# A change to a kernel

A Trainium2 kernel in raw Bass. Each change is traced through the code before it is run; then its result is given, and at the end why.

## The inputs

The reference program's inputs, by name, type and shape:

~~~text
x: float32 [2, 2048, 512]
cond_8: float32 [2, 8]
L0_cond_weight: float32 [8, 512, 512]
L0_cond_mask: float32 [512, 512]
L0_cond_bias: float32 [512]
L0_ffn_w_gate: float32 [2048, 512]
L0_ffn_w_up: float32 [2048, 512]
L0_ffn_w_down: float32 [512, 2048]
~~~

## The kernel

This version passes the check below. Parts that the changes do not touch are left out, as marked.

~~~python
from contextlib import ExitStack
import concourse.bass as bass
from concourse import mybir
F32 = mybir.dt.float32
BF16 = mybir.dt.bfloat16
F16 = mybir.dt.float16
ALU = mybir.AluOpType
ACT = mybir.ActivationFunctionType
AX = mybir.AxisListType
P = 128
BATCH, SEQ, HID, INNER, G = 2, 2048, 512, 2048, 8
TILES = BATCH * SEQ // P
HALF = TILES // BATCH
KH = HID // P
CH = INNER // 512
# ... lines 16 to 21 left out
XSLOTS = 8
LATE = TILES - 2
# ... lines 24 to 31 left out
ROUND = 12582912.0
QMAX = 127.0
FLOOR = 1e-5
GATE, UP, MIX = 4, 0, 6
GA, GB, LAST = (4, 6, 0), (5, 7, 3), (6, 7, UP)
DOWN, UDOWN = 2, 3
GFIRST = 3
GROUPS = HALF - GFIRST
GSTEP = 2 * GFIRST
USTEP = 10
# ... lines 42 to 45 left out
NB = HID // 2
# ... lines 47 to 58 left out
KB = KI // 2
QBUF = 4
LOOP = range(3, 7)
def build(nc, xT, x, y_col, wcond, mask, bias, w_gate, w_up, w_down, out):
    with ExitStack() as ctx:
        def sb(name, shape, dt):
            return ctx.enter_context(nc.sbuf_tensor(name, shape, dt))
        def sem(name):
            return ctx.enter_context(nc.semaphore(name))
        tern_gate = sb("tern_gate", [P, CH, KH, 512], F16)
        tern_up = sb("tern_up", [P, CH, KH, 512], F16)
# ... lines 70 to 81 left out
        prod = area[:, 0:4096].rearrange("p (b n) -> p b n", b=2)
        qsum = area[:, 4096:6144].bitcast(F16).rearrange("p (i k n) -> p i k n", i=4, k=KB)
        q2 = area[:, 6144:7168].bitcast(F16)
# ... lines 85 to 95 left out
        ushared = post[:, 3584:4096]
# ... lines 97 to 101 left out
        bias_sb = sb("bias_sb", [P, HID], F32)
# ... lines 103 to 122 left out
        p_scale = sb("p_scale", [P, 2], F32)
# ... lines 124 to 130 left out
        ps = ctx.enter_context(nc.psum_tensor("ps", [P, 8, 512], F32))
        s_small = sem("s_small")
        s_bias = sem("s_bias")
        s_mask = [[sem(f"s_mask{b}_{k}") for k in range(KH)] for b in range(BATCH)]
        s_wc = [[sem(f"s_wc{k}_{i}") for i in range(4)] for k in range(KH)]
# ... lines 136 to 138 left out
        s_q2T = [sem(f"s_q2T{i}") for i in range(2)]
# ... lines 140 to 180 left out
        prod_ready = sem("prod_ready")
        part_ready = sem("part_ready")
        p_col = sem("p_col")
# ... lines 184 to 186 left out
        even_rounded = sem("even_rounded")
# ... lines 188 to 190 left out
        up_half_psum = sem("up_half_psum")
# ... lines 192 to 197 left out
        gc22_done = [sem(f"gc22_done{q}") for q in range(3)]
        gsilu_ready = [sem(f"gsilu_ready{q}") for q in range(2)]
# ... lines 200 to 210 left out
        q2_ready = [sem(f"q2_ready{i}") for i in range(2)]
        down_psum = sem("down_psum")
        result_ready = sem("result_ready")
# ... lines 214 to 220 stand in the diff
                   tern_down[:, :].rearrange("p (a k) n -> p a (k n)", a=PIECES).bitcast(BF16)]
        terns = [tern_gate[:, :].rearrange("p c k n -> p c (k n)"), tern_up[:, :].rearrange("p c k n -> p c (k n)"),
                 tern_down[:, :].rearrange("p (a k) n -> p a (k n)", a=PIECES)]
# ... lines 224 to 227 left out
        def _(sp):
# ... lines 229 to 254 left out
            sp.dma_start(bias_sb[:, :], bias.partition_broadcast(P)).then_inc(s_bias, 16)
# ... lines 256 to 269 left out
            sp.wait_ge(mix_psum, 2 * KH)
# ... lines 271 to 300 left out
            def transpose_q2(t):
                if t >= QBUF:
                    sp.wait_ge(down_psum, 7 * ((t - QBUF) // 2 + 1))
                for half in range(2):
                    sp.wait_ge(q2_ready[half], t + 1)
                    sp.dma_start_transpose(q2T[:, t % QBUF, KB * half:KB * half + KB, :],
                                           q2[:, 1024 * half:1024 * half + 1024]).then_inc(s_q2T[half], 16)
            def store(t):
                par = t % 2
                sp.wait_ge(result_ready, t + 1)
                sp.dma_start(out[t], result[:, par]).then_inc(s_store[par], 16)
                if t + 2 < LATE:
                    sp.dma_start(x_res[:, par], x[t + 2]).then_inc(s_xres[par], 16)
# ... lines 314 to 323 stand in the diff
                if s == 4:
                    for q in range(QSLOTS):
                        sp.wait_ge(s_qT[q], 16 * (TILES // QSLOTS))
                    for i in range(2):
                        sp.dma_start(x_tail[:, i], x[LATE + i]).then_inc(s_xtail, 16)
            transpose_q2(TILES - 1)
            store(LATE - 2)
            sp.wait_ge(last_ready, 1)
            sp.dma_start(out[LATE], h_sb[:, 0]).then_inc(s_last, 16)
            for half in range(2):
                cut = slice(NB * half, NB * half + NB)
                sp.wait_ge(last_ready, 2 + half)
                sp.dma_start(out[LATE + 1][:, cut], h_sb[:, 1, cut]).then_inc(s_last, 16)
# ... lines 337 to 340 left out
        def _(pool):
# ... lines 342 to 346 left out
            def combine_gate(q):
                combos, done = gcombo[q], gcombo_ready[q]
                pool.wait_ge(tern_done, PIECES)
                pool.wait_ge(cond_psum, LATE - 2 if q == 0 else LATE)
# ... lines 351 to 359 left out
            def combine_cond(b):
# ... lines 361 to 363 left out
                pool.wait_ge((w_bot0_ready, w_bot1_ready)[b], KH)
# ... lines 365 to 370 left out
            def apply_mask(k):
                pool.wait_ge(half_merged, 2 * k + 2)
                pool.wait_ge(s_mask[1][k], 16)
                nc.gpsimd.tensor_tensor(w_bot[:, 1, k], w_bot[:, 1, k], mask_sb[:, 1, k], ALU.mult).then_inc(w_bot1_ready, 1)
# ... lines 375 to 425 left out
            def unit_of(t):
                pool.wait_ge(p_col, 3 * t + 1)
                nc.gpsimd.tensor_scalar(out_unit[:, t:t + 1], p_max[:, t % 2:t % 2 + 1], up_step[:, t:t + 1], w_mean[:, 2:3],
                                        ALU.mult, ALU.mult).then_inc(unit_done, 1)
            def finish_first(j):
# ... lines 431 to 433 left out
                nc.gpsimd.tensor_tensor(result[:, 0], result[:, 0], x_res[:, 0], ALU.add).then_inc(result_ready, 1)
            def scale_c22(j):
                pool.wait_ge(c22_done, j + 1)
                nc.gpsimd.tensor_scalar(result[:, 1, NB:HID], result[:, 1, NB:HID], out_unit[:, 2 * j + 1:2 * j + 2], 1.0,
                                        ALU.mult, ALU.mult).then_inc(c22_scaled, 1)
            def finish_second(j):
# ... lines 440 to 442 left out
                nc.gpsimd.tensor_tensor(result[:, 1], result[:, 1], x_res[:, 1], ALU.add).then_inc(result_ready, 1)
            def add_tiles(g, i):
                t0, t1, b = GSTEP + 2 * g, GSTEP + 2 * g + 1, g % 2
                a11, a12, a21, a22 = qT[:, t0, 0:2], qT[:, t0, 2:4], qT[:, t1, 0:2], qT[:, t1, 2:4]
                if i == 0:
                    if g == 0:
                        pool.wait_ge(cond_psum, TILES)
                        for q in range(QSLOTS):
                            pool.wait_ge(s_qT[q], 16 * ((LATE - 1 - q) // QSLOTS + 1))
                    if g == GROUPS - 1:
                        for q in range(QSLOTS):
                            pool.wait_ge(s_qT[q], 16 * (TILES // QSLOTS))
# ... lines 455 to 461 left out
                in0, in1, op = ((a21, a22, ALU.add), (gsum[:, b, 0], a11, ALU.subtract), (a11, a21, ALU.subtract),
                                (a12, gsum[:, b, 1], ALU.subtract))[i]
                nc.gpsimd.tensor_tensor(gsum[:, b, i], in0, in1, op).then_inc(gsum_ready, 1)
            def combine_up(k):
                b11, b12, b21, b22 = tern_up[:, 0, k], tern_up[:, 2, k], tern_up[:, 0, 2 + k], tern_up[:, 2, 2 + k]
                if k == 0:
                    pool.wait_ge(prod_ready, 4 * GSTEP)
# ... lines 469 to 478 left out
                pool.wait_ge(down_psum, 7 * j - 2)
                nc.gpsimd.tensor_tensor(qsum[:, 3], q2T[:, b0, KB:KI], qsum[:, 1], ALU.subtract).then_inc(sum3_ready, 1)
            def second_sum(j):
# ... lines 482 to 505 stand in the diff
            for t in range(USTEP - 1):
                if t % 2 == 0:
                    if GSTEP - 2 <= t:
# ... lines 509 to 521 left out
                    combine_up(t - GSTEP)
                unit_of(t)
                if t == 1:
                    combine_gate(1)
# ... lines 526 to 534 stand in the diff
                finish_second((t - 5) // 2)
                unit_of(t)
                second_sum((t - 3) // 2)
                if t + 1 < TILES - 2:
                    add_tiles((t - GSTEP + 3) // 2, 0)
                    add_tiles((t - GSTEP + 3) // 2, 1)
# ... lines 541 to 548 stand in the diff
            finish_first(PAIRS - 1)
            scale_c22(PAIRS - 1)
            finish_second(PAIRS - 1)
        @block.scalar
        def _(act):
            def abs_sum_piece(m, a):
                act.wait_ge(s_raw[m][a], 16)
                if m == 2 and a == 0:
                    act.wait_ge(w_bot1_ready, KH)
# ... lines 558 to 560 left out
            def cond_convert(t):
# ... lines 562 to 564 left out
                nc.scalar.activation(q_sb[:, q], h_sb[:, slot], ACT.Copy, bias=-ROUND).then_inc(q_ready, 1)
            def cond_round(t):
                slot = t % HSLOTS
                act.wait_ge(h_col, 3 * t + 3)
                nc.scalar.activation(h_sb[:, slot], h_sb[:, slot], ACT.Copy, bias=ROUND, scale=h_inv[:, slot:slot + 1]
# ... lines 570 to 572 left out
            def seed_bias(r):
# ... lines 574 to 578 left out
                nc.scalar.activation(ps[:, pair_banks(r)[1], 0:NB], bias_sb[:, 0:NB], ACT.Copy).then_inc(cond_seeded, 1)
            def copy_first(r):
# ... lines 581 to 584 left out
                nc.scalar.activation(ps[:, b0, 0:NB], ps[:, b1, 0:NB], ACT.Copy).then_inc(cond_copied, 1)
            def scale_down(a):
                act.wait_ge(mean_step, 9)
                nc.scalar.activation(raws[2][:, a], raws[2][:, a], ACT.Copy, bias=ROUND, scale=w_inv[:, 2:3]).then_inc(scaled_down, 1)
            def pair_round(r, i):
# ... lines 590 to 592 left out
                nc.scalar.activation(h_sb[:, t % HSLOTS], ps[:, pair_banks(r)[i]], ACT.Copy, bias=ROUND, scale=h_inv[:, c:c + 1]
# ... lines 594 to 600 left out
            def silu_chunk(s, i):
# ... lines 602 to 605 left out
                if n >= 2:
                    act.wait_ge(prod_ready, n - 1)
                bank = (GATE, GATE + 1)[i % 2] if s < GSTEP - 1 else GB[i % 2]
                nc.scalar.activation(silu[:, n % 2], ps[:, bank], ACT.Silu, scale=unit_column(s)).then_inc(silu_ready, 1)
            def copy_gshared(g, q):
                act.wait_ge(group_psum[q], 7 * g + 1)
                if g > 0:
                    act.wait_ge(gc22_done[q], g)
                nc.scalar.activation(gshared[:, q], ps[:, GA[q]], ACT.Copy).then_inc(gshared_copied[q], 1)
            def copy_ushared(n):
                act.wait_ge(group_psum[2], 7 * n + 1)
                if n > 0:
                    act.wait_ge(gc22_done[2], n)
# ... lines 619 to 625 stand in the diff
                if g == 0:
                    act.wait_ge(silu_ready, 4 * GSTEP)
                nc.scalar.activation(ps[:, GB[q]], ps[:, GA[q]], ACT.Copy).then_inc(gseed_copied[q], 1)
            def silu_block(g, q, i):
# ... lines 630 to 634 left out
                else:
                    act.wait_ge(gc22_done[q], g + 1)
                if g > 0 or i >= 2:
                    act.wait_ge(prod_ready, 4 * s + q + (-3, -1, 1, 3)[i])
                source = (ps[:, GB[q]], ps[:, GB[q]], ps[:, GA[q]], gc22[:, q])[i]
                nc.scalar.activation(gsilu[:, q, i % 2], source, ACT.Silu, scale=unit_column(s + i // 2)
                                     ).then_inc(gsilu_ready[q], 1)
            def round_tile(t, par):
# ... lines 643 to 652 stand in the diff
                else:
                    act.wait_ge(last_rounded, half + 1)
                if t > 0:
                    act.wait_ge(s_q2T[half], 16 * t)
                nc.scalar.activation(q2[:, 1024 * half:1024 * half + 1024], prod[:, par, 1024 * half:1024 * half + 1024],
                                     ACT.Copy, bias=-ROUND).then_inc(q2_ready[half], 1)
            def copy_shared(j):
# ... lines 660 to 662 left out
                bank, cut = down_places(j)[1]
                nc.scalar.activation(shared, ps[:, bank, cut], ACT.Copy).then_inc(shared_copied, 1)
            def copy_seed(j):
                act.wait_ge(down_psum, 7 * j + 2)
                act.wait_ge(shared_copied, j + 1)
                (abank, acut), (bank, cut) = down_places(j)
                nc.scalar.activation(ps[:, bank, cut], ps[:, abank, acut], ACT.Copy).then_inc(seed_copied, 1)
            def scale_c11(j):
# ... lines 671 to 674 left out
                bank, cut = down_places(j)[1]
                nc.scalar.activation(result[:, 0, 0:NB], ps[:, bank, cut], ACT.Copy, scale=out_unit[:, 2 * j:2 * j + 1]
                                     ).then_inc(c11_out, 1)
            def scale_c12(j):
# ... lines 679 to 682 left out
                bank, cut = down_places(j)[1]
                nc.scalar.activation(result[:, 0, NB:HID], ps[:, bank, cut], ACT.Copy, scale=out_unit[:, 2 * j:2 * j + 1]
# ... lines 685 to 731 left out
            def even_step(s):
# ... lines 733 to 744 left out
                if g is not None:
                    convert(s - 2, 0, 1)
# ... lines 747 to 754 left out
                if s > 0:
                    convert(s - 1, 1, 0)
                if j is not None:
                    scale_c12(j)
                if s > 0:
                    convert(s - 1, 1, 1)
                if g is None:
                    silu_chunk(s, 3)
                if s == 2:
                    cond_round(LATE + 1)
# ... lines 765 to 776 left out
                copy_useed(nxt - UFIRST)
                copy_seed(j)
            def last_step():
                for i in (2, 3):
# ... lines 781 to 787 stand in the diff
                j, g = (s - 4) // 2, (s - GSTEP) // 2
# ... lines 789 to 798 stand in the diff
                nc.scalar.dma_start(wc[:, 0, 2 * i:2 * i + 2], wcond[0, :, 2 * i:2 * i + 2]).then_inc(s_wc[0][i], 16)
            act.wait_ge(s_small, 16)
            nc.scalar.activation(warm[:, :], y_sb[:, 0:1], ACT.Silu)
            act.wait_ge(half_ready, 1)
            for k in range(KH):
                act.wait_ge(mix_psum, 2 * k + 1)
                for b in range(BATCH):
                    nc.scalar.activation(w_bot[:, b, k], ps[:, MIX], ACT.Copy, scale=half_on[:, b:b + 1]
# ... lines 807 to 858 left out
            act.wait_ge(result_ready, LATE)
            nc.scalar.dma_start(out[LATE - 1], result[:, 1]).then_inc(s_store[1], 16)
        @block.vector
        def _(dve):
            def mix_weights():
# ... lines 864 to 866 left out
                nc.vector.tensor_reduce(half_on[:, :], ident[:, :].rearrange("p (c h m) -> p h c m", h=2, m=T16), AX.XY,
                                        ALU.add).then_inc(half_ready, 1)
# ... lines 869 to 874 left out
            def merge_halves(k):
                for b in range(BATCH):
                    dve.wait_ge(mix_psum, 2 * k + 2)
                    dve.wait_ge(half_copied, 2 * k + b + 1)
                    nc.vector.scalar_tensor_tensor(out=w_bot[:, b, k], in0=ps[:, MIX + 1], scalar=half_on[:, 1 - b:2 - b],
                                                   in1=w_bot[:, b, k], op0=ALU.mult, op1=ALU.add).then_inc(half_merged, 1)
                    if b == 0:
                        apply_mask(k)
            def apply_mask(k):
                dve.wait_ge(half_merged, 2 * k + 1)
                dve.wait_ge(s_mask[0][k], 16)
                nc.vector.tensor_tensor(w_bot[:, 0, k], w_bot[:, 0, k], mask_sb[:, 0, k], ALU.mult).then_inc(w_bot0_ready, 1)
            def weight_mean(m):
                dve.wait_ge(abs_all_done, m + 1)
                nc.vector.tensor_reduce(w_mean[:, 3:4], ps[:, SUM_BANK[m], 0:PIECES], AX.X, ALU.add).then_inc(mean_step, 1)
# ... lines 890 to 894 left out
            def ternary_piece(m, a):
# ... lines 896 to 900 left out
                nc.vector.tensor_scalar(terns[m][:, a], raws[m][:, a], -ROUND, 1.0, ALU.add, ALU.min).then_inc(clipped, 1)
                dve.wait_ge(clipped, n + 1)
                nc.vector.tensor_scalar(terns[m][:, a], terns[m][:, a], -1.0, None, ALU.max).then_inc(tern_done, 1)
            def cond_tile(t):
# ... lines 905 to 908 left out
                nc.vector.tensor_tensor(h_sb[:, slot], ps[:, cond_bank(t)], bias_sb[:, :], ALU.add).then_inc(h_ready, 1)
# ... lines 910 to 921 left out
            def pair_share(r):
                dve.wait_ge(bias_diff_ready, 1)
                if r == PAIR0:
                    dve.wait_ge(w_bot1_ready, KH)
# ... lines 926 to 928 left out
            def pair_seed(r):
# ... lines 930 to 932 left out
                nc.vector.tensor_tensor(ps[:, b0, NB:HID], ps[:, b1, 0:NB], pair_shared(r), ALU.add).then_inc(cond_summed, 1)
            def pair_c22(r):
# ... lines 935 to 937 left out
                nc.vector.tensor_tensor(ps[:, b1, NB:HID], ps[:, b1, 0:NB], pair_shared(r), ALU.add).then_inc(cond_c22, 1)
            def pair_largest(r):
# ... lines 940 to 946 left out
                for i in range(2):
                    nc.vector.tensor_scalar(h_unit[:, 2 * r + i:2 * r + i + 1], h_max[:, c + i:c + i + 1], FLOOR, 1.0 / QMAX,
                                            ALU.max, ALU.mult).then_inc(h_col, 1)
                dve.wait_ge(h_col, 6 * r + 4)
                nc.vector.reciprocal(h_inv[:, c:c + 2], h_unit[:, 2 * r:2 * r + 2]).then_inc(h_col, 2)
            def unit_step(half, i):
                cut = slice(HALF * half, HALF * half + HALF)
# ... lines 954 to 961 left out
                if i == 2:
                    dve.wait_ge(units_ready, 4 * half + 2)
                    nc.vector.reciprocal(step_inv[:, cut], up_step[:, cut]).then_inc(units_ready, 1)
# ... lines 965 to 970 left out
            def add_blocks(j, i, b0, b1):
# ... lines 972 to 974 left out
                if i == 0:
                    for half in range(2):
                        dve.wait_ge(s_q2T[half], 32 * j + 32)
# ... lines 978 to 981 left out
                in0, in1, op = ((a21, a22, ALU.add), (qsum[:, 0], a11, ALU.subtract), (a11, a21, ALU.subtract),
# ... lines 983 to 985 left out
            def sum_seed(j):
# ... lines 987 to 989 left out
                bank, cut = down_places(j)[1]
                nc.vector.tensor_tensor(ps[:, bank, cut], ps[:, DOWN, 0:NB], shared, ALU.add).then_inc(seed_summed, 1)
            def sum_c22(j):
# ... lines 993 to 996 left out
                nc.vector.tensor_tensor(result[:, 1, NB:HID], ps[:, DOWN, 0:NB], shared, ALU.add).then_inc(c22_done, 1)
            def finish_last(i, c=None):
# ... lines 999 to 1002 left out
                dve.wait_ge(unit_done, TILES)
                nc.vector.scalar_tensor_tensor(out=h_sb[:, i, lo:hi], in0=ps[:, bank, 0:hi - lo], scalar=column(out_unit, LATE + i),
                                               in1=x_tail[:, i, lo:hi], op0=ALU.mult, op1=ALU.add).then_inc(last_ready, 1)
            def product(s, par, i, g=None, n=None):
# ... lines 1007 to 1009 left out
                else:
                    dve.wait_ge(gsilu_ready[i % 2], 4 * g + 2 * par + i // 2 + 1)
                    source = gsilu[:, i % 2, i // 2]
                up = ps[:, GB[2] if isinstance(s, int) and s == USTEP - 1 and i == 2 else UP + i % 2]
                if n is None:
                    dve.wait_ge(up_psum, 4 * s + i + 1)
# ... lines 1016 to 1025 stand in the diff
                if i % 2 == 0 and not (isinstance(s, int) and s < 2):
                    dve.wait_ge(q2_ready[i // 2], s - 1)
                nc.vector.tensor_tensor(prod[:, par, 512 * i:512 * i + 512], up, source, ALU.mult
                                        ).then_inc(prod_ready, 1)
            def sum_gseed(g, q):
                dve.wait_ge(group_psum[q], 7 * g + 4)
                dve.wait_ge(gshared_copied[q], g + 1)
                dve.wait_ge(gsilu_ready[q], 4 * g + 1)
                nc.vector.tensor_tensor(ps[:, GB[q]], ps[:, GA[q]], gshared[:, q], ALU.add).then_inc(gseed_summed[q], 1)
            def sum_gc22(g, q):
                first = isinstance(g, int) and g == 0
                dve.wait_ge(group_psum[q], 7 * g + 5)
                if not first:
                    dve.wait_ge(gsilu_ready[q], 4 * g)
                nc.vector.tensor_tensor(gc22[:, q], ps[:, GA[q]], gshared[:, q], ALU.add).then_inc(gc22_done[q], 1)
            def sum_useed(n):
                dve.wait_ge(group_psum[2], 7 * n + 4)
                dve.wait_ge(gshared_copied[2], n + 1)
                dve.wait_ge(prod_ready, 8 * n + 4 * USTEP + 1)
# ... lines 1045 to 1051 stand in the diff
                                        ).then_inc(part_ready, 2)
            def largest(s, par, i, lo, hi):
                dve.wait_ge(prod_ready, 4 * s + hi)
                nc.vector.tensor_reduce(p_part[:, par, i:i + 1], prod[:, par, 512 * lo:512 * hi], AX.X, ALU.max,
                                        apply_absolute_value=True).then_inc(part_ready, 1)
            def step(s, par, late=None, j=None, b0=0, g=None):
# ... lines 1058 to 1065 left out
                last = isinstance(s, int) and s == TILES - 1
# ... lines 1067 to 1072 left out
                if j is not None and par == 1:
                    add_blocks(j, 1, b0, b1)
                    if not (isinstance(s, int) and s == USTEP - 1):
# ... lines 1076 to 1093 left out
            def half_step(s, par, j, b0, g, n):
                last = isinstance(s, int) and s == TILES - 1
# ... lines 1096 to 1107 left out
                if par == 1:
                    add_blocks(j, 1, b0, b0 + 1)
                else:
                    sum_seed(j)
# ... lines 1112 to 1120 stand in the diff
                if par == 0:
                    sum_c22(j)
                    largest(s, par, 1, 2, 4)
                elif last:
# ... lines 1125 to 1128 left out
            def find_scale(s, par, two=True):
# ... lines 1130 to 1132 left out
                nc.vector.tensor_scalar(p_max[:, par:par + 1], p_part[:, par, 0:1], p_part[:, par, 1:2] if two else column(p_floor, s),
                                        column(p_floor, s), ALU.max, ALU.max).then_inc(p_col, 1)
                dve.wait_ge(p_col, 3 * s + 1)
                nc.vector.reciprocal(p_inv[:, par:par + 1], p_max[:, par:par + 1]).then_inc(p_col, 1)
                dve.wait_ge(p_col, 3 * s + 2)
                nc.vector.tensor_scalar(p_scale[:, par:par + 1], p_inv[:, par:par + 1], QMAX, None, ALU.mult
                                        ).then_inc(p_col, 1)
            def round_last():
                dve.wait_ge(p_col, 3 * TILES)
                for half in range(2):
                    cut = prod[:, 1, 1024 * half:1024 * half + 1024]
                    nc.vector.tensor_scalar(cut, cut, p_scale[:, 1:2], ROUND, ALU.mult, ALU.add).then_inc(last_rounded, 1)
            mix_weights()
            for k in range(KH):
# ... lines 1147 to 1180 left out
            step(1, 1, LATE)
            step(2, 0, LATE + 1)
            step(3, 1, j=0, b0=0)
            for s in range(4, USTEP):
                step(s, s % 2, j=(s - 4 + s % 2) // 2, b0=(s - 4 + s % 2) % QBUF,
                     g=(s - GSTEP) // 2 if s >= GSTEP else None)
                if s < 8:
                    unit_step(1, s - 4)
                if s == 7:
# ... lines 1190 to 1196 stand in the diff
                half_step(4 * u + 3, 1, 2 * u, 0, 2 * u + 1 - GFIRST, 2 * u + 1 - USTEP // 2)
            for s in range(4 * LOOP[-1] + 4, TILES):
                half_step(s, s % 2, (s - 4 + s % 2) // 2, (s - 4 + s % 2) % QBUF, (s - GSTEP) // 2, (s - USTEP) // 2)
            round_last()
            add_blocks(PAIRS - 1, 3, (LATE - 2) % QBUF, (LATE - 1) % QBUF)
            sum_seed(PAIRS - 1)
            add_blocks(PAIRS - 1, 2, (LATE - 2) % QBUF, (LATE - 1) % QBUF)
# ... lines 1204 to 1208 left out
        def _(pe):
            def cond_products(t, ks):
                for k in ks:
                    ins = nc.tensor.matmul(ps[:, cond_bank(t)], xT_sb[:, t % XSLOTS, k], w_bot[:, t // HALF, k],
                                           start=(k == 0), stop=(k == KH - 1))
                    if k == KH - 1:
                        ins.then_inc(cond_psum, 1)
            def mix_products(k):
# ... lines 1217 to 1219 left out
                for half in range(2):
                    for c in range(4):
                        if half == 0:
                            pe.wait_ge(s_wc[k][c], 16)
                        ins = nc.tensor.matmul(ps[32 * c:32 * c + 32, MIX + half], mix_w[:, T16 * half:T16 * half + 32],
                                               wc[:, k, 2 * c + half], start=True, stop=True)
                    ins.then_inc(mix_psum, 1)
# ... lines 1227 to 1232 left out
            def tile_of(t, k):
                return qT[:, t, k] if isinstance(t, int) else qT[:, bass.ds(t, 1), k].rearrange("p a n -> p (a n)")
            def gate_chunk(s, i):
# ... lines 1236 to 1238 left out
                if s == GSTEP - 1:
                    bank = GB[i % 2]
                    if i == 0:
                        pe.wait_ge(silu_ready, 4 * s)
                    if i == 1:
                        pe.wait_ge(h_ready, tiles_read(TILES - 1))
                for k in range(KH):
                    ins = nc.tensor.matmul(ps[:, bank], tile_of(s, k), tern_gate[:, i, k], start=(k == 0), stop=(k == KH - 1))
                ins.then_inc(gate_psum, 1)
            def up_chunk(s, i):
                if not (isinstance(s, int) and s == 0 and i < 2):
                    pe.wait_ge(prod_ready, 4 * s + i - 1)
                bank = UP + i % 2
                if isinstance(s, int) and s == USTEP - 1 and i == 2:
                    bank = GB[2]
                    pe.wait_ge(c12_out, UDOWN)
                for k in range(KH):
                    ins = nc.tensor.matmul(ps[:, bank], tile_of(s, k), tern_up[:, i, k], start=(k == 0), stop=(k == KH - 1))
# ... lines 1257 to 1265 stand in the diff
                up_chunk(s, i)
            def group_product(g, q, i, t0, b):
                n = g if q < 2 else g - UFIRST
                first = isinstance(n, int) and n == 0
                if i == 0:
                    if q == 2:
                        if first:
                            pe.wait_ge(ucombo_ready, 8)
                        pe.wait_ge(prod_ready, 4 * t0 - 3)
                    elif first:
                        pe.wait_ge(gcombo_ready[q], 8)
                        pe.wait_ge(h_ready, tiles_read(TILES - 1))
                        pe.wait_ge(silu_ready, 4 * GSTEP - 4)
                    else:
                        pe.wait_ge(gsilu_ready[q], 4 * g - 1)
# ... lines 1281 to 1286 left out
                if i == 6:
                    pe.wait_ge(gc22_done[q], n + 1)
                if i in (0, 3, 4, 5):
                    pe.wait_ge(gsum_ready, 4 * g + (1, 0, 0, 2, 4, 3)[i])
                bank = (GA, GA, GB, GA, GA, GB, GA)[i][q]
                for k in range(2):
                    if i in (1, 2, 6):
                        tile = tile_of(t0 + (1 if i == 6 else 0), k + (0 if i == 1 else 2))
# ... lines 1295 to 1299 left out
                    else:
                        weight = (ucombo[0][:, k], tern_up[:, 0, k], tern_up[:, 0, 2 + k], ucombo[1][:, k], ucombo[2][:, k],
                                  tern_up[:, 2, 2 + k], ucombo[3][:, k])[i]
                    ins = nc.tensor.matmul(ps[:, bank], tile, weight, start=(i < 2 and k == 0), stop=(k == 1),
                                           skip_group_check=(i >= 2))
                ins.then_inc(group_psum[q], 1)
            def down_product(j, i, b0, b1):
# ... lines 1307 to 1313 left out
                if i == 0 and isinstance(j, int) and j == PAIRS - 1:
                    pe.wait_ge(gsilu_ready[0], 4 * GROUPS - 2)
# ... lines 1316 to 1325 left out
                if i in (1, 2):
                    pe.wait_ge(s_q2T[i - 1], 32 * j + 16)
                if i == 6:
                    pe.wait_ge(s_q2T[1], 32 * j + 32)
# ... lines 1330 to 1335 left out
                bank, cut = down_places(j)[(1, 0, 1, 0, 1, 0, 0)[i]]
                for k in range(KB):
# ... lines 1338 to 1341 left out
                    ins = nc.tensor.matmul(ps[:, bank, cut], tile, weight, start=(i < (2 if apart(j) else 1) and k == 0), stop=(k == KB - 1),
                                           skip_group_check=(i >= (2 if apart(j) else 1)))
                ins.then_inc(down_psum, 1)
            def down_plain(t, half):
                pe.wait_ge(s_q2T[half], 16 * t + 16)
                for k in range(KB * half, KB * half + KB):
                    ins = nc.tensor.matmul(ps[:, LAST[0]], q2T[:, t % QBUF, k], tern_down[:, k], start=(k == 0),
                                           stop=(k == KI - 1))
                if half == 1:
                    ins.then_inc(plain_psum, 1)
            def down_cut(t, half, c):
                pe.wait_ge(s_q2T[half], 16 * t + 16)
                if half == 0 and c == 0:
                    pe.wait_ge(prod_ready, 4 * TILES)
                for k in range(KB * half, KB * half + KB):
                    ins = nc.tensor.matmul(ps[:, LAST[1 + c], 0:NB], q2T[:, t % QBUF, k],
                                           tern_down[:, k, NB * c:NB * c + NB], start=(k == 0), stop=(k == KI - 1))
                if half == 1:
                    ins.then_inc(plain_psum, 1)
# ... lines 1361 to 1377 left out
            def pair_product(r, i):
# ... lines 1379 to 1404 left out
                for k in range(2):
# ... lines 1406 to 1409 left out
                    ins = nc.tensor.matmul(place, tile, weight, start=(i == 0 and k == 0), stop=(k == 1),
# ... lines 1411 to 1417 left out
                if i == 4:
                    ins.then_inc(cond_u3, 1)
                if i == 6:
                    ins.then_inc(cond_psum, 2)
            for t in range(EARLY, SEEDED):
                pe.wait_ge(s_xT[t % XSLOTS], 16 * (t // XSLOTS + 1))
                if t == MIX:
                    pe.wait_ge(half_copied, 2 * KH)
                if t == MIX + 1:
                    pe.wait_ge(half_merged, 2 * KH)
                cond_products(t, range(KH))
            for r in range(PAIR0, PAIR_END):
                if r == HALF // 2:
                    pe.wait_ge(w_bot1_ready, KH)
# ... lines 1432 to 1446 left out
            for s in range(3):
                if s < 2:
                    pe.wait_ge(s_qT[s], 16)
                else:
                    for q in range(QSLOTS):
                        pe.wait_ge(s_qT[q], 16 * ((LATE - 1 - q) // QSLOTS + 1))
                if s == 0:
                    pe.wait_ge(tern_done, PIECES)
                    pe.wait_ge(h_rounded, LATE - 4)
# ... lines 1456 to 1460 left out
                    pe.wait_ge(h_rounded, LATE - 2)
# ... lines 1462 to 1475 left out
            pe.wait_ge(h_rounded, LATE)
# ... lines 1477 to 1536 left out
            step(3, 1, 0, 0, None, 0)
            for s in range(4, USTEP):
                g = (s - GSTEP) // 2
                step(s, s % 2, (s - 4 + s % 2) // 2, (s - 4 + s % 2) % QBUF, g if s >= GSTEP - 1 else None, g % 2)
# ... lines 1541 to 1547 stand in the diff
                odd_half_step(4 * u + 3, 2 * u, 0, 2 * u + 1 - GFIRST, 1 - GFIRST % 2)
            for q in range(QSLOTS):
                pe.wait_ge(s_qT[q], 16 * (TILES // QSLOTS))
            for s in range(4 * LOOP[-1] + 4, TILES):
                g = (s - GSTEP) // 2
                (even_half_step, odd_half_step)[s % 2](s, (s - 4 + s % 2) // 2, (s - 4 + s % 2) % QBUF,
                                                       g if s < TILES - 1 else None, g % 2)
            b0 = (LATE - 2) % QBUF
            down_product(PAIRS - 1, 2, b0, b0 + 1)
            down_product(PAIRS - 1, 3, b0, b0 + 1)
            for half in range(2):
                down_plain(LATE, half)
            down_product(PAIRS - 1, 4, b0, b0 + 1)
            down_product(PAIRS - 1, 5, b0, b0 + 1)
            for c in range(2):
                down_cut(LATE + 1, 0, c)
            down_product(PAIRS - 1, 6, b0, b0 + 1)
            for c in range(2):
                down_cut(LATE + 1, 1, c)
def kernel(x, cond_8, L0_cond_weight, L0_cond_mask, L0_cond_bias, L0_ffn_w_gate, L0_ffn_w_up, L0_ffn_w_down):
# ... lines 1568 to 1573 left out
    tiles = x.reshape(TILES, P, HID)
    swap = np.arange(P) ^ T16
    xT = tiles.reshape(TILES, P, KH, P).transpose(0, 3, 2, 1)
    xT = np.concatenate([xT[:HALF], xT[HALF:][:, swap]])
    mask = np.asarray(L0_cond_mask).reshape(HID, KH, P).transpose(2, 1, 0)
# ... lines 1579 to 1595 left out
~~~

## The check

Each version is built for the chip and then run in the instruction-level simulator with its race detector on. The run must end, and the outputs must be finite and agree with the reference within bounds. A version can fail by a data race, a semaphore race, a deadlock, NaN or inf, wrong values, a read of memory that it has not written, or a refusal by the build. The simulator fills memory that was never written with NaN and refuses most reads of bytes that still belong to an earlier tile. The race detector takes semaphore waits and drains, with what follows from them, as order. Queue order serves between TensorE's matmuls and transposes, except in the row-tile case below; on another engine it does not order a compute instruction's write after an earlier compute instruction's read, whatever the distance. It also counts as data races, when nothing orders them, two engines on one PSUM bank and 32-partition quadrant, reads included; two matmuls from different row tiles of one tiling mode into one bank and quadrant; and two Pool instructions in which different Q7 cores both read or both write the same 16 partitions, the cores being counted from each operand's start partition. A wait on an engine's compute instruction covers its earlier compute instructions. Most reads of SBUF or PSUM bytes last written under another tensor's name are refused, padding included.

## Change 1, to the kernel above

~~~diff
--- before.py
+++ after.py
@@ -214,7 +214,6 @@
         plain_psum = sem("plain_psum")
         last_ready = sem("last_ready")
         last_rounded = sem("last_rounded")
-        tail_rounded = sem("tail_rounded")
         raws = [raw_a, raw_b, raw_a]
         abs_out = [tern_gate[:, :].rearrange("p c k n -> p c (k n)").bitcast(BF16),
                    tern_up[:, :].rearrange("p c k n -> p c (k n)").bitcast(BF16),
@@ -314,10 +313,10 @@
             for s in range(1, TILES):
                 if s % 2 == 1 and s >= 5:
                     store(s - 5)
-                    if s == TILES - 1:
+                    if s >= USTEP - 1:
                         transpose_q2(s - 1)
                     store(s - 4)
-                if s < TILES - 1:
+                if s % 2 == 0 or s < USTEP - 1:
                     transpose_q2(s - 1)
                 if s in (2, 3):
                     transpose_q(LATE + s - 2)
@@ -482,24 +481,12 @@
                 b0 = 2 * j % QBUF
                 pool.wait_ge(down_psum, 7 * j - 1)
                 nc.gpsimd.tensor_tensor(qsum[:, 2], q2T[:, b0, 0:KB], q2T[:, b0 + 1, 0:KB], ALU.subtract).then_inc(sum2_ready, 1)
-            def round_even(t):
+            def round_half(t, half):
                 pool.wait_ge(p_col, 3 * t + 3)
-                nc.gpsimd.tensor_scalar(prod[:, 0], prod[:, 0], p_scale[:, 0:1], ROUND, ALU.mult, ALU.add).then_inc(even_rounded, 1)
-            def convert_even(t):
-                pool.wait_ge(even_rounded, (t - USTEP) // 2 + 2)
-                for half in range(2):
-                    cut = slice(1024 * half, 1024 * half + 1024)
-                    pool.wait_ge(s_q2T[half], 16 * t)
-                    nc.gpsimd.tensor_scalar(q2[:, cut], prod[:, 0, cut], -ROUND, 1.0, ALU.add, ALU.mult).then_inc(q2_ready[half], 1)
-            def round_first_half(t):
-                pool.wait_ge(p_col, 3 * t + 3)
-                cut = prod[:, 0, 0:1024]
+                cut = prod[:, 0, 1024 * half:1024 * half + 1024]
                 nc.gpsimd.tensor_scalar(cut, cut, p_scale[:, 0:1], ROUND, ALU.mult, ALU.add).then_inc(even_rounded, 1)
             def convert_half(t, half):
-                if half == 0:
-                    pool.wait_ge(even_rounded, (t - USTEP) // 2 + 2)
-                else:
-                    pool.wait_ge(tail_rounded, 1)
+                pool.wait_ge(even_rounded, t - USTEP + 3 + half)
                 pool.wait_ge(s_q2T[half], 16 * t)
                 cut = slice(1024 * half, 1024 * half + 1024)
                 nc.gpsimd.tensor_scalar(q2[:, cut], prod[:, 0, cut], -ROUND, 1.0, ALU.add, ALU.mult).then_inc(q2_ready[half], 1)
@@ -526,9 +513,10 @@
                 if t == 2:
                     combine_gate(0)
             for t in range(USTEP - 1, TILES - 1, 2):
-                round_even(t - 1)
+                for half in range(2):
+                    round_half(t - 1, half)
+                    convert_half(t - 1, half)
                 scale_c22((t - 5) // 2)
-                convert_even(t - 1)
                 add_tiles((t - GSTEP + 1) // 2, 3)
                 add_tiles((t - GSTEP + 1) // 2, 2)
                 third_sum((t - 3) // 2)
@@ -541,8 +529,8 @@
                 finish_first((t - 3) // 2)
                 unit_of(t + 1)
             scale_c22(PAIRS - 2)
-            round_first_half(LATE)
             for half in range(2):
+                round_half(LATE, half)
                 convert_half(LATE, half)
             finish_second(PAIRS - 2)
             unit_of(TILES - 1)
@@ -619,7 +607,7 @@
                 nc.scalar.activation(ushared, ps[:, GA[2]], ACT.Copy).then_inc(gshared_copied[2], 1)
             def copy_useed(n):
                 act.wait_ge(group_psum[2], 7 * n + 2)
-                act.wait_ge(prod_ready, 4 * (USTEP - 1) + 3 if n == 0 else 4 * (USTEP + 2 * n - 2) + 3)
+                act.wait_ge(prod_ready, 4 * (USTEP + 2 * n - 1) + 3)
                 nc.scalar.activation(ps[:, GB[2]], ps[:, GA[2]], ACT.Copy).then_inc(gseed_copied[2], 1)
             def copy_gseed(g, q):
                 act.wait_ge(group_psum[q], 7 * g + 2)
@@ -643,10 +631,6 @@
                 act.wait_ge(p_col, 3 * t + 3)
                 nc.scalar.activation(prod[:, par], prod[:, par], ACT.Copy, bias=ROUND, scale=p_scale[:, par:par + 1]
                                      ).then_inc(p_rounded, 1)
-            def round_half(t, half):
-                act.wait_ge(p_col, 3 * t + 3)
-                cut = prod[:, t % 2, 1024 * half:1024 * half + 1024]
-                nc.scalar.activation(cut, cut, ACT.Copy, bias=ROUND, scale=p_scale[:, t % 2:t % 2 + 1]).then_inc(tail_rounded, 1)
             def convert(t, par, half):
                 if t < TILES - 1:
                     act.wait_ge(p_rounded, t + 1 if t < USTEP - 2 else USTEP - 2 + (t - USTEP + 3) // 2)
@@ -781,7 +765,6 @@
                     for q in range(2):
                         silu_block(GROUPS - 1, q, i)
                 scale_c21(PAIRS - 2)
-                round_half(LATE, 1)
                 copy_shared(PAIRS - 1)
                 copy_seed(PAIRS - 1)
             def even_half_step(s):
@@ -789,10 +772,10 @@
                 for q in range(2):
                     silu_block(g, q, 0)
                 round_tile(s - 1, 1)
+                convert(s - 1, 1, 0)
                 scale_c11(j)
                 for q in range(2):
                     silu_block(g, q, 1)
-                convert(s - 1, 1, 0)
                 convert(s - 1, 1, 1)
                 scale_c12(j)
             for i in range(4):
@@ -1016,10 +999,10 @@
                 elif i % 2 == 1:
                     dve.wait_ge(up_half_psum, 2 * s + i // 2 + 1 - 2 * USTEP)
                     if isinstance(s, int) and s == TILES - 1 and i == 3:
-                        up = ps[:, GB[2]]
+                        up = ps[:, GB[1]]
                 elif i == 2 and par == 1:
                     dve.wait_ge(gc22_done[2], n + 1)
-                    up = bias_sb[:, :]
+                    up = ps[:, GB[2]]
                 else:
                     dve.wait_ge(group_psum[2], 7 * n + (3, 7, 6)[i + par])
                     up = ps[:, (GB, GA)[par][2]]
@@ -1045,7 +1028,8 @@
                 nc.vector.tensor_tensor(ps[:, GB[2]], ps[:, GA[2]], ushared, ALU.add).then_inc(gseed_summed[2], 1)
             def sum_uc22(n):
                 dve.wait_ge(group_psum[2], 7 * n + 5)
-                nc.vector.tensor_tensor(bias_sb[:, :], ps[:, GA[2]], ushared, ALU.add).then_inc(gc22_done[2], 1)
+                dve.wait_ge(prod_ready, 8 * n + 4 * USTEP + 3)
+                nc.vector.tensor_tensor(ps[:, GB[2]], ps[:, GA[2]], ushared, ALU.add).then_inc(gc22_done[2], 1)
             def largest_of_all(s, par):
                 dve.wait_ge(prod_ready, 4 * s + 4)
                 nc.vector.tensor_reduce(p_part[:, par, 0:1], prod[:, par], AX.X, ALU.max, apply_absolute_value=True
@@ -1112,9 +1096,10 @@
                     for q in range(2):
                         sum_gc22(g, q)
                     largest(s, par, 0, 0, 2)
-                    sum_uc22(n)
                 if not last:
                     product(s, par, 2, g, n)
+                if par == 0:
+                    sum_uc22(n)
                 if last:
                     largest(s, par, 0, 0, 3)
                 product(s, par, 3, g, n)
@@ -1190,7 +1175,7 @@
                     dve.wait_ge(units_ready, 8)
             for s in range(USTEP, 4 * LOOP[0]):
                 half_step(s, s % 2, (s - 4 + s % 2) // 2, (s - 4 + s % 2) % QBUF, (s - GSTEP) // 2, (s - USTEP) // 2)
-            with dve.Fori(LOOP[0], LOOP[-1] + 1, 1) as u:
+            for u in LOOP:
                 half_step(4 * u, 0, 2 * u - 2, 0, 2 * u - GFIRST, 2 * u - USTEP // 2)
                 half_step(4 * u + 1, 1, 2 * u - 1, 2, 2 * u - GFIRST, 2 * u - USTEP // 2)
                 half_step(4 * u + 2, 0, 2 * u - 1, 2, 2 * u + 1 - GFIRST, 2 * u + 1 - USTEP // 2)
@@ -1257,9 +1242,12 @@
                 ins.then_inc(up_psum, 1)
             def half_chunk(s, i):
                 final = isinstance(s, int) and s == TILES - 1 and i == 3
-                pe.wait_ge(prod_ready, 4 * s - 1 if final else 4 * s + i - 1)
+                if final:
+                    pe.wait_ge(gsilu_ready[1], 4 * GROUPS - 2)
+                else:
+                    pe.wait_ge(prod_ready, 4 * s + i - 1)
                 for k in range(KH):
-                    ins = nc.tensor.matmul(ps[:, GB[2] if final else UP + 1], tile_of(s, k), tern_up[:, i, k], start=(k == 0), stop=(k == KH - 1))
+                    ins = nc.tensor.matmul(ps[:, GB[1] if final else UP + 1], tile_of(s, k), tern_up[:, i, k], start=(k == 0), stop=(k == KH - 1))
                 ins.then_inc(up_half_psum, 1)
             def chunk(s, i):
                 gate_chunk(s, i)
@@ -1541,7 +1529,7 @@
             for s in range(USTEP, 4 * LOOP[0]):
                 g = (s - GSTEP) // 2
                 (even_half_step, odd_half_step)[s % 2](s, (s - 4 + s % 2) // 2, (s - 4 + s % 2) % QBUF, g, g % 2)
-            with pe.Fori(LOOP[0], LOOP[-1] + 1, 1) as u:
+            for u in LOOP:
                 even_half_step(4 * u, 2 * u - 2, 0, 2 * u - GFIRST, GFIRST % 2)
                 odd_half_step(4 * u + 1, 2 * u - 1, 2, 2 * u - GFIRST, GFIRST % 2)
                 even_half_step(4 * u + 2, 2 * u - 1, 2, 2 * u + 1 - GFIRST, 1 - GFIRST % 2)
~~~

### Trace

1. Hunks in order.
   - `tail_rounded` is dropped.
   - sp: from s >= USTEP-1 = 9, odd s puts `transpose_q2(s - 1)` between the two stores.
   - pool: `round_even`/`convert_even` become per-half `round_half`/`convert_half` on prod[:, 0], q2, even_rounded and q2_ready. The tail for LATE = 30 uses the same pair.
   - act: `copy_useed` waits on prod_ready 4*(USTEP+2n-1)+3. `round_half` is removed from act and from `last_step`. In `even_half_step` the first convert moves ahead of `scale_c11`.
   - dve: the product's i == 2, par 1 source is now ps GB[2] (bank 0), and the final i == 3 source is GB[1] (bank 7). `sum_uc22` writes ps GB[2] instead of bias_sb and comes after product(s,0,2). Fori becomes a Python loop.
   - pe: the final `half_chunk` uses GB[1] and waits gsilu_ready[1]. Fori becomes a Python loop.

   Constants: TILES = 32, HALF = 16, GROUPS = 13, GA = (4,6,0) and GB = (5,7,3).

2. Correction to step 1: GA, GB, LAST are three separate tuples, `(4, 6, 0), (5, 7, 3), (6, 7, UP)`. So GA[2] = 0 = UP and GB[2] = 3 = UDOWN. `sum_uc22` therefore reads bank 0 and writes bank 3. GB[1] is bank 7. UP + 1 is bank 1, and the down products use DOWN = 2 plus whatever `down_places` gives, which is left out.

3. even_rounded counts. Before USTEP, some even tile may increment it once: the old wait was (t-USTEP)//2+2, with t = 8 giving 1, t = 10 giving 2 and t = 30 giving 12. In the new code t = 8, half 0 waits 8-10+3+0 = 1 and half 1 waits 2. The increments are two per even t from t = 8: t = 8 gives 1 and 2. t = 10 waits 3 and 4, and its increments are 3 and 4. t = 30 waits 23 and 24: tiles 8..28 give 22 increments, then 23 and 24. These are exact. The printed pool loop is range(9, 31, 2), so t-1 = 8..28, then LATE. No other reader of even_rounded is printed.

4. Can pool's half 1 rounding harm a reader? Round half 0 reads prod[:,0,0:1024] after p_col 3t+3. That follows the DVE maximum, which waits on all products, so the data is complete. The convert reads only its own half, and each increment follows its own instruction. The Q7 cores cover the same partitions in each instruction. Round half 1 after convert half 0 touches disjoint bytes. DVE's next `product(s,0,i)` waits q2_ready[i//2] >= s-1. At i = 0 this covers q2_ready[0] for tile s-2. At i = 2 it covers q2_ready[1]. For i = 1 and 3 the DVE has already waited. The half-split covers each half's rounding through its own convert.

5. q2 and the transpose. `convert_half(t, half)` waits s_q2T[half] >= 16*t, so the transpose of tile t-1 has read q2. The order on q2_ready must be tile by tile. For odd t the act convert also waits 16*t, meaning the transpose of t-1, which waits q2_ready[half] >= t. Increments are therefore chained between pool and act.

6. Sp order for odd s >= 9: store(s-5), transpose_q2(s-1), store(s-4). For s = 9 this is store(4), transpose(8), store(5). Even s transposes s-1 (s = 10 gives 9). Every tile is transposed once: s = 31 gives 30, and `transpose_q2(TILES - 1)` follows. Does store(s-5) hold up transpose(s-1)? It waits result_ready >= s-4, which for s = 9 is tile 4, finished by pool `finish_first`. `finish_first((t - 3) // 2)` at t = 9 handles j = 3, tile 6. With two results per j, result_ready 5 is `finish_first(2)`, done in the earlier loop. At s = 9, store(4) thus needs j = 2's first, which pool issues before trip t = 9. store(5) needs `finish_second((t - 5) // 2)` = 2 at t = 9, after convert 8. The transpose used to come after store(5); now it comes before. It needs q2_ready for tile 8, which pool issues at the top of trip 9. That needs p_col of 8 from DVE, with no dependency on store(5) unless through s_store. Store(5) delivers x_res for tile 7 and frees result for `scale_c21` and `scale_c22`. Does DVE step(8) need these? The `sum_c22` of j writing result[:,1] needs the store of 2j-1.

7. Is there a cycle through the delayed store? transpose(8) waits on down_psum 7*((8-4)//2+1) = 21, which is j = 0..2 complete. Product i = 6 of j = 2 needs transpose 5 only, plus banks freed by `sum_c22(2)` or `scale_c12(2)`. j = 2 covers tiles 4 and 5, handled in steps s = 7 to 9. `sum_c22(2)` in step 8 writes result[:,1], needing the store of tile 3, and that is store(3), issued at s = 7. So nothing in j = 2 needs store(5), which is itself j = 2's second result. For the last trip s = 31, this order already existed. Generally transpose(s-1) needs j = (s-5)/2 products and store(s-4) is that j's second tile. The same relation holds and the chain is acyclic.

8. Act order in `even_half_step`: silu i = 0, round_tile(s-1), convert(s-1,1,0), scale_c11(j), silu i = 1, convert(s-1,1,1), scale_c12(j). Take s = 10: convert(9) waits s_q2T[0] >= 144, the transpose of tile 8. Can that transpose depend on scale_c11(3)? It needs down_psum 21 and q2_ready 9 from pool. It is also queued on sp behind store(4), j = 2's first result, whose scale_c11(2) and scale_c12(2) are in step s = 8. The old order had store(5) ahead as well. Pool's converts of 8 come before scale_c22(2), which waits c22_done from DVE step 8. Pool's finish_second(1)-type work is earlier. No dependence on c11(3) appears.

9. Does DVE wait behind act in step 10 before giving p_col of tile 9? p_col of 9 is from step 9. Act is in order, and its round_tile already waits on that. No new cycle follows.

10. `sum_uc22(n)` now writes bank 3. Prior contents: product 2 of group n (i = 2, bank GB[2]), seeded by `copy_useed` and increased by i = 5. The bank sequence from (GA, GA, GB, GA, GA, GB, GA) is i = 0 GA, 1 GA, 2 GB, 3 GA, 4 GA, 5 GB, 6 GA. Readers are (3,7,6)[i+par] with (GB, GA)[par]. par 0 i = 0 reads GB at 3. par 1 i = 0 reads GA at 7. par 0 i = 2 reads GB at 6, where i+par = 2 picks 6. par 1 i = 2 reads uc22. So bank 3 holds chunk 0, then chunk 2 of the even tile, and `sum_uc22` must follow product(s,0,2). It now does, and waits prod_ready 8n+40+3, with s = 10+2n giving 4s+3, exactly that product.

11. Who gates i = 6 into GA? `pe.wait_ge(gc22_done[q], n + 1)` for i == 6. PE now waits for product(s,0,2), which needs i = 5 at count 6. i = 5 is issued before i = 6 and its gsum wait is 4g+3. i = 5 also needs the bank 3 seed from `sum_useed`, which waits prod_ready 8n+41, i.e. product(s,0,0). No circle, provided PE issues nothing between that DVE needs later. `product(s,0,2)` waits q2_ready[1] >= s-1, the tile s-2 convert by pool, which comes early. The i = 1 product before it needs `half_chunk(s,1)`, whose placement in PE's step is left out, as before.

12. Does PE's wait on q = 2 i = 6 block something that DVE needs before product(s,0,2)? Before it, DVE runs sum_c22-independent work, among it sum_gc22 for q = 0,1 (group_psum[0,1] at 5) and sum_seed(j). Should PE issue group 2's i = 6 before those, the old code's `sum_uc22` was also after them, with only product 2 between. That product needs only group_psum[2] at 7n+6 and silu (gsilu_ready[0] 4g+2), plus q2_ready[1] >= s-1. gsilu[0] count 4g+2 comes from act's silu_block(g,0,1) in the even step. This is a new dependency of PE i = 6 on act's silu block 1, after scale_c11(j), with the convert now in front. scale_c11(j) waits for down_psum of j. If PE issues the down product that c11 needs after group 2's i = 6, a circle would arise. The order is in left-out lines 1477 to 1536.

13. silu_block(g,0,1) reads GB[0] after group_psum[0] i = 5, presumably. scale_c11 needs j's product 2 or so, with j = (s-4)//2, the pair begun in the previous odd step. convert(s-1,1,0) needs the transpose of tile s-2, whose sp wait on down_psum is 7*((s-6)//2+1) = 7*(s-4)/2. At s = 10 this is 21, pair j-1 complete, finished before pair 3 starts. So the convert needs nothing from PE's current pair. Product 5 of the down pair waits here on the sum from pool's `second_sum`. `add_blocks(j, 3)` ordering is hidden. Nothing printed closes a circle.

14. Readers of bank 3 after the sum: product(s+1,1,2) waits gc22_done[2] >= n+1 and reads ps bank 3. Next writer: `copy_useed(n+1)` now waits prod_ready 4*(USTEP+2n+1)+3, which is 4*(s+1)+3 for the old n, exactly product i = 2 of the odd tile. For n = 0 this is 4*9+3 = 39, equal to the old first case. PE product i = 0,1 of group n+1 writes GA[2] only, with start. i = 2 comes after gseed_copied presumably, since GB's seed is needed. So bank 3 is not overwritten early.

15. Can `copy_useed(n+1)` with its later wait deadlock? It was 4*(USTEP+2n-2)+3 (even tile's i = 2, s-2) and is now one odd tile's i = 2. Act issues `copy_useed(nxt - UFIRST)` inside its odd step's tail. At odd step s+1, nxt's group is for s+2. It waits for DVE's product(s+1,1,2), which needs gc22_done and gsilu_ready[0] of 4g+2+1+1 = 4g+4. Silu_block(g,0,3) must precede the copy on act. The order in `odd` lines 765 to 776 shows only `copy_useed(...)` then `copy_seed(j)` at the end, and silu 2,3 are probably earlier. DVE before product(s+1,1,2) does add_blocks(j,1) and possibly sum_gseed/gseed work of the next group, plus sum_seed only for par 0. `copy_seed(j)` comes after `copy_useed` on act. DVE par == 1 does not call sum_seed in the printed lines. Product(s+1,1,1) needs half_chunk(s+1,1), which waits prod_ready 4(s+1).

16. PE in the odd step issues group g+1's products i = 0,1 for q = 2, with i = 0 waiting `prod_ready, 4 * t0 - 3`: t0 = s+2 gives 4(s+1)+1, the GA read by product i = 0. Then i = 1 raises group_psum to 7(n+1)+2, which `copy_useed` needs. DVE's product i = 2 needs no later PE product. Product i = 2 is thus reachable. The old final half chunk used GB[2].

17. The final chunk i = 3 of tile 31 now targets bank 7. Bank 7's last readers and writers: group q = 1's GB, last g = 12. silu_block(12,1,0) and (12,1,1) read GB[1] as i = 0,1. PE waits gsilu_ready[1] >= 4*13-2 = 50 = 4*12+2, so both reads are done. silu i = 2 reads GA (bank 6), i = 3 reads gc22. Further writers of bank 7 include `sum_gseed(12,1)`, before silu 1, and PE's own i = 5. `copy_gseed` for g = 13 does not occur since `last_step` does not call it.

18. LAST = (6, 7, 0): `down_cut(31, 0, 0)` writes LAST[1] = bank 7. It waits prod_ready 4*TILES = 128 when half 0, c 0, so DVE's product(31, i = 3) has read bank 7. `down_plain` uses bank 6 after gsilu GA reads and predates the change. down_places(PAIRS-1) may be `apart`, with banks in left-out lines: its wait `gsilu_ready[0], 4*GROUPS-2` mirrors GB[0] = bank 5, DOWN-like use for the last pair. It waits on q = 0 only, so bank 7 is not implied. Bank 7 is hence free for the final chunk.

19. Does DVE wait for the right count on the final chunk? up_half_psum 2*31+1+1-20 = 44: tiles 10..31 give 22*2 = 44. The final chunk's old wait 4s-1 = 123 protected bank 3's product(30,0,2). The new one drops prod_ready, needing only bank 7. Its tern_up and qT operands are stable. It follows half_chunk(31,1) or not; counts need order i = 1 then i = 3, in left-out code, unchanged.

20. The last DVE step: par 1, last. `product(31,1,2)` is where? `if not last: product(s,par,2)` means the last step does 2 earlier in hidden lines. `largest(s,par,0,0,3)` waits 4s+3. product(31,1,2) reads bank 3 after gc22_done[2] >= n+1 with n = 10. Nothing writes bank 3 then unless LAST or down_places do; LAST's UP is bank 0. `down_places(PAIRS-1)` may use bank 3, which earlier served as a down bank, but its lines are absent. The old final chunk used bank 3 until product i = 3 at 4*TILES, so the pair's places could not safely include bank 3 before that.

21. Could the new bank 3 traffic collide with other engines? DVE `sum_uc22` writes bank 3 after group_psum[2] 7n+5 and product(s,0,2), which waited 7n+6, so PE's i = 5 is finished and i = 6 writes bank 0 after gc22_done. The DVE read of bank 0 comes at group 5 with PE's i = 6 held. Act's copy_useed(n) has long finished. Both operands: in0 is PSUM and ushared is SBUF, so one PSUM input, legal. fp32 output is legal in PSUM. ushared is overwritten by `copy_ushared(n+1)` after gc22_done[2] >= n+1, closed. The product's source is gsilu in SBUF, up in PSUM, legal.

22. DVE self-order: `sum_uc22` overwrites bank 3 after product(s,0,2) read it, and the wait 8n+43 orders it. product(s+1,1,2)'s read waits gc22_done. Next `sum_useed(n+1)` waits prod_ready 8(n+1)+41, which is after product(s+2,0,0), and group 4.

23. In the Python loops, u is an int, so `isinstance(s, int)` tests become true for s = 12..27. `apart(j)`, `j == PAIRS - 1` with j up to 12 and PAIRS 15 stay false. `s < 2` and `s == TILES-1` are false. n == 0 `first` is not met. g = 2u-3 and n = 2u-5 match the group formula: s = 12 gives (12-6)//2 = 3 and (12-10)//2 = 1. Only dve and pe change; semaphore counts are absolute, and other engines are untouched. Waits computed from ints equal those from registers. `tile_of` takes qT[:, t, k] directly.

24. bias_sb after the change has no late writer, so bias readers are safer. Act's tail: `last_step` no longer rounds tile 30, and pool does both halves, ordered by p_col 93. `convert(31)` uses last_rounded. `unit_of(31)` on pool waits p_col 94 after those converts; DVE product(31) needs no pool work beyond finish. p_max is read by unit_of(30), whose position is unchanged.

25. Weighing: bank 3 reuse, the final chunk in bank 7, and the counts on even_rounded and prod_ready all close. The riskiest new access is the `sum_uc22` write to bank 3, closed by `dve.wait_ge(prod_ready, 8 * n + 4 * USTEP + 3)` and by the stricter `copy_useed` wait. The remaining risk is a circular wait through unprinted step orders on PE and act, of which no printed line shows one. The forecast is a pass.

Verdict before the run: it passes the check (chance of passing: 77 in 100).

### Result

The version passed the check.

## Why change 1 passed

A near version failed with a data race:

~~~text
PsumBankConflict: PSUM bank conflict (core 0): DVE READ(ps) and the earlier PE WRITE(ps) both use PSUM bank 3, partitions 0-31, and nothing orders them: the earlier instruction is PE instruction #1963 and engine DVE is only synchronized with PE instructions through #1951.
Prior Instruction I-5948 :  PE Matmult out=[dt.float32@ps_set+1536:[[4096, 128], [1, 512]]] in=[dt.float16@tern_up_set+7680:[[8192, 128], [1, 512]], dt.float16@qT_set+16256:[[16384, 128], [1, 128]]] start_tensor_calc=False stop_tensor_calc=True tile_size=(128, 128) tile_position=(0, 0)  update:S[up_half_psum]++1
[cut]
~~~

From that version to this one (the hunks that bear on the fault; 3 others are left out):

~~~diff
--- before.py
+++ after.py
@@ -1000,5 +1000,5 @@
                     dve.wait_ge(up_half_psum, 2 * s + i // 2 + 1 - 2 * USTEP)
                     if isinstance(s, int) and s == TILES - 1 and i == 3:
-                        up = ps[:, GB[2]]
+                        up = ps[:, GB[1]]
                 elif i == 2 and par == 1:
                     dve.wait_ge(gc22_done[2], n + 1)
@@ -1243,7 +1243,10 @@
             def half_chunk(s, i):
                 final = isinstance(s, int) and s == TILES - 1 and i == 3
-                pe.wait_ge(prod_ready, 4 * s - 1 if final else 4 * s + i - 1)
+                if final:
+                    pe.wait_ge(gsilu_ready[1], 4 * GROUPS - 2)
+                else:
+                    pe.wait_ge(prod_ready, 4 * s + i - 1)
                 for k in range(KH):
-                    ins = nc.tensor.matmul(ps[:, GB[2] if final else UP + 1], tile_of(s, k), tern_up[:, i, k], start=(k == 0), stop=(k == KH - 1))
+                    ins = nc.tensor.matmul(ps[:, GB[1] if final else UP + 1], tile_of(s, k), tern_up[:, i, k], start=(k == 0), stop=(k == KH - 1))
                 ins.then_inc(up_half_psum, 1)
             def chunk(s, i):
~~~

Putting C22 of the up product in PSUM lengthens the life of bank 3. `sum_uc22(10)` writes it after product 123, and `product(31, 1, 2)` reads it as product 127. Before the change C22 sat in `bias_sb`, so the last chunk could take bank 3 once `prod_ready` reached 4*31-1 = 123.

The near version kept that bank and wait. Its message names the PE write: bank 3 (+1536); `tern_up` 7680 = 3*2048+3*512, so chunk 3, k 3; `qT` 16256 = 31*512+3*128, so tile 31; and it updates `up_half_psum`. That is the final `half_chunk`. The unordered DVE read is likely `product(31, 1, 2)`, since product i = 3 waits for this very chunk.

Here both ends use `GB[1]`, bank 7. `pe.wait_ge(gsilu_ready[1], 4 * GROUPS - 2)` is 50 = 4*12+2, met only after ScalarE has read bank 7 for blocks 0 and 1 of the last group. `down_cut` then takes bank 7 only after `prod_ready` 128. Between groups, bank 3 is held by `copy_useed`'s wait for the odd tile's product 2.

The deciding rule comes from the check and the PSUM page: two engines on one bank and quadrant need an order.

On a chip. No chip run of this version is shown, and a pass in the simulator leaves that open.

The trace in hindsight. Step 17 decided it, with 18 and 20: the final chunk moves to bank 7, free at 50, and bank 3 keeps C22. Step 19 recounts 123 correctly as `product(30, 0, 2)`, but does not say that this wait no longer frees bank 3.

Step 1's "ps GB[2] (bank 0)" is false: bank 3, as step 2 has it. Step 10's "seeded by `copy_useed` and increased by i = 5" skips `sum_useed`, which overwrites bank 3 between the two; step 11 names that seed. Step 24's "DVE product(31) needs no pool work beyond finish" is false: its i = 0 and i = 2 wait `q2_ready` >= 30, which counts Pool's converts of tiles 8 to 28.

Steps 12, 13, 15 and 16 rested on unprinted PE and ScalarE orders; step 14 presumed the `gseed_copied` wait; steps 18 and 20 guessed at `down_places`. The pass settles the doubts about a circular wait and those banks in the simulator only.

To carry over. When an intermediate moves from SBUF into a PSUM bank, recount every later user of that bank, the special last chunk included: a wait that covered the bank's old last reader may stop short of the new one.
